# A change to a kernel

A Trainium2 kernel in raw Bass. Each change is traced through the code before it is run; then its result is given, and at the end why.

## The inputs

The reference program's inputs, by name, type and shape:

~~~text
x: float32 [2, 1024, 256]
ctx_1024: float32 [2, 77, 256]
L0_attn_Wq: float32 [256, 1024]
L0_attn_Wk: float32 [256, 1024]
L0_attn_Wv: float32 [256, 1024]
L0_attn_Wo: float32 [1024, 256]
L0_attn_W_feat: float32 [64, 128]
L0_xattn_Wq: float32 [256, 256]
L0_xattn_Wk: float32 [256, 256]
L0_xattn_Wv: float32 [256, 256]
L0_xattn_lambda_q1: float32 [8]
L0_xattn_lambda_q2: float32 [8]
L0_xattn_lambda_k1: float32 [8]
L0_xattn_lambda_k2: float32 [8]
L0_ffn_gate_w: float32 [16, 256]
L0_ffn_e_bias: float32 [16]
L0_ffn_gate_proj: float32 [16, 128, 256]
L0_ffn_up_proj: float32 [16, 128, 256]
L0_ffn_down_proj: float32 [16, 256, 128]
L0_ffn_shared_gate_w: float32 [128, 256]
L0_ffn_shared_up_w: float32 [128, 256]
L0_ffn_shared_down_w: float32 [256, 128]
~~~

## The kernel

This version passes the check below. Parts that the changes do not touch are left out, as marked.

~~~python
import itertools
from collections import deque
from contextlib import ExitStack
from functools import partial
import numpy as np
import concourse.bass as bass
from concourse import mybir
ALU = mybir.AluOpType
ACT = mybir.ActivationFunctionType
AX = mybir.AxisListType
F32 = mybir.dt.float32
F16 = mybir.dt.float16
I32 = mybir.dt.int32
U8 = mybir.dt.uint8
P = 128
B, S, D = 2, 1024, 256
CTX = 77
H, HD, NF = 16, 64, 128
PAIRS = H // 2
XHALVES, XD = 32, 8
XV = 16
NE, INTER, NGROUP, PER_GROUP, TOPK_GROUP, TOPK = 16, 128, 4, 4, 2, 4
SCALING = 2.5
LN_EPS = 1e-5
EPS = 1e-6 * NF
LAMBDA_INIT = 0.8
W_SCALE = 64.0
TB = 512
NT = TB // P
NBLK = B * S // TB
BLK_PER_BATCH = S // TB
KD = D // P
V1 = HD + 1
GH = 4
NG = XHALVES // GH
GN = GH * CTX
GC = 3
CHUNKS = NG * GC
RING = 2 * GC
LAG = 4
STAGED = 3
MAX_SCALE = 64.0
GV = GH * (XV + 1)
EXPERTS = NE + 1
GU = 2 * D
FW = GU + D
ROOT_STEPS = 12
DENSE = NBLK - 1
GROUPS = ((0, 1, 2),)
NGRP = len(GROUPS)
GROUP_OF = {b: g for g, blocks in enumerate(GROUPS) for b in blocks}
TOKENS = [len(blocks) * TB for blocks in GROUPS]
REGION = [t + P for t in TOKENS]
TILES = [2 * -(-(t * TOPK // P + NE - 1) // 2) for t in TOKENS]
PAIRS_OF = [t // 2 for t in TILES]
FIRST_BLOCKS = GROUPS[0][:-1]
LOADED = 16
ROUND = 1.5 * 2 ** 23
EARLY = (len(FIRST_BLOCKS) * TB * TOPK - NE * (P - 1)) // P // LOADED * LOADED
TABLES = ((0, EARLY), (EARLY, TILES[0]))
SPARE = [t - n * TOPK // P for t, n in zip(TILES, TOKENS)]
ROWS = [NE * r + s * P for r, s in zip(REGION, SPARE)]
TILE_BASE = [sum(TILES[:g]) for g in range(NGRP)]
PAIR_BASE = [sum(PAIRS_OF[:g]) for g in range(NGRP)]
PER_E, PER_R = 4, 2
RW = D + 2 * NE
NOWHERE = TOPK * max(TOKENS)
NOWHERES = NE + max(SPARE)
XG, YB, YG = 8, 3, 3
DR = 3
WROW = 64
COLS = 64
PIECE = 512
UP, DOWN = 2, 4
def weighs(b, last_chunk):
    return [("weigh", b, m) for g in range(NG) if last_chunk == GC * g + GC - 1 for m in (2 * g, 2 * g + 1)]
ATT = dict(project=(-2.194, -1.194), turn_keys=(1.648, 2.648), q_features=0.8, k_features=0.9, attend=(1.6999, 2.6999),
           state=(2.7, 3.7), output=(3.7, 4.7), turn_output=5.629, values_0=-0.391, values_1=0.185)
CHAIN = dict(first=3.86, first_d=0.011, out=4.03, out_d=0.204, norm1=4.79, turn=5.51, queries=5.52, scores=6.373,
# ... lines 80 to 86 left out
HOLD = dict(values=0.285, project=0.65, turn_keys=0.342, q_features=0.754, state=0.5, attend=0.427, turn_output=0.51,
# ... lines 88 to 91 left out
MISC = dict(clear_d=0.6, values=0.6, values_d=0.05, split=-0.8, split_d=0.2, context=0.5, keys=4.126, tail=8.0, setup=-0.661, setup_d=1.0, load_x=2.087, split_x=-5.327, load_stream=12.607,
# ... lines 93 to 95 left out
    def put(when, kind, b, n):
        jobs.append((when, len(jobs), (kind, b, n)))
# ... lines 98 to 185 left out
END = dict(first=-4.321, first_d=0.2, out=-3.608, out_d=0.617, norm1=-0.273, turn=-0.263, queries=-0.064,
# ... lines 187 to 190 left out
def tile_time(k):
    early = EARLY // 2
    return END["early"] + k * END["early_d"] if k < early else END["late"] + (k - early) * END["late_d"]
def end_jobs(put_at, at):
    def put(when, kind, b, n):
        put_at(at + when, kind, b, n)
# ... lines 197 to 219 left out
CHAIN_KINDS = ("project_first", "project_out", "norm1", "turn_stream", "queries", "scores", "turn_maxima", "probs",
               "weigh", "norm2", "turn_cross", "gate", "shared_up", "shared_down", "route")
def job_bank(kind, b, n):
    if kind == "weigh":
        return (kind, b, n // 2)
    if kind == "project first":
        return ("project out", b, n)
    if kind == "project out":
        return (kind, b, n // 2)
    return (kind, b, n)
ON_PSUM = ("values", "project", "turn keys", "q features", "state", "attend", "turn output", "k features", "output",
# ... lines 231 to 233 left out
KEY_BANK, VALUE_BANK = 6, 7
FIRST_BANKS = NT
TOTAL_BANKS = (6, 7)
# ... lines 237 to 241 left out
    for i, (when, (kind, b, n)) in enumerate(timed):
# ... lines 243 to 247 left out
        elif kind in ON_PSUM:
# ... lines 249 to 261 left out
LATER = dict(
# ... lines 263 to 267 left out
def engine_order(timed, engine):
    later = LATER[engine]
    def when(i):
        at, (kind, b, n) = timed[i]
        name = kind.replace(" ", "_")
        if b == DENSE and name in CHAIN_KINDS:
            name += "_last"
        return at + later.get(name, 0.0), i
    return [timed[i][1] for i in sorted(range(len(timed)), key=when)]
class Signal:
    def __init__(self, sem, per, unit, base=0):
        self.sem, self.per, self.unit, self.base = sem, per, unit, base
    def after(self, base, per):
        return Signal(self.sem, per, self.unit, base)
    def __call__(self, block, n):
        return self.sem, self.base + (block * self.per + n) * self.unit
def decoder_layer(nc, x, xT, ctxT, wq, wk, wv, wo, wfeat, xwqT, xwkT, xwvT, lam_q1, lam_q2, lam_k1,
                  lam_k2, gate_wT, e_bias, ffn_w, out):
    with ExitStack() as stack:
        def sb(name, shape, dt=F32):
            return stack.enter_context(nc.sbuf_tensor(name, shape, dt))
        def signal(name, per=1, unit=1):
            return Signal(stack.enter_context(nc.semaphore(name)), per, unit)
        TIMED = schedule()
        ORDER = {engine: engine_order(TIMED, engine) for engine in LATER}
        LATE = set(ORDER["scalar"][ORDER["scalar"].index(("gate", DENSE, 0)) + 1:])
        w_qkv = sb("w_qkv", [P, 3 * 2 * KD * H * HD], F16)
        WN = 2 * KD * H * HD
# ... lines 296 to 307 left out
        before_g = sb("before_g", [P, NGROUP, NGROUP], F16)
        count_i = sb("count_i", [P, TOPK], I32)
        count = sb("count", [P, TOPK])
        tile_i = sb("tile_i", [P, 1], I32)
        tile_f = sb("tile_f", [P, 1])
        pack_e = sb("pack_e", [P, max(TILES) // PER_E])
        pack_r = sb("pack_r", [P, max(TILES) // PER_R])
        pick = sb("pick", [WROW + NE, NE], F16)
        shift = sb("shift", [P, NT])
        start_i = sb("start_i", [P, NGRP, NE], I32)
        start = sb("start", [P, NGRP, NE])
        zero_row = sb("zero_row", [P, D + NE + NOWHERES])
        nowhere_i = sb("nowhere_i", [P, NOWHERES], I32)
        token_i = sb("token_i", [P, NT], I32)
        token_4 = sb("token_4", [P, NT, 1])
        bias = sb("bias", [P, NE])
        lam_in = sb("lam_in", [P, 4, XD])
        lam_prod = sb("lam_prod", [P, 2, XD])
        lam_sum = sb("lam_sum", [P, 2])
# ... lines 327 to 331 left out
        row_mem = sb("rows", [P, 2, NT, RW])
        stream = row_mem[:, :, :, 0:D]
        late_mem = sb("late_mem", [P, 3072])
        qk_mem = sb("qk", [P, 2 * 2 * 4 * TB], F16)
# ... lines 336 to 340 left out
        def carve(mem, pos, cols):
            pos[0] += cols
            return mem[:, pos[0] - cols:pos[0]]
# ... lines 344 to 365 left out
        st = sb("st", [P, NT, 6])
        mv = sb("mv", [P, NT, 2])
        rstd = sb("rstd", [P, NT, 1])
        root_v = sb("root_v", [P, NT, 1])
        root_a = sb("root_a", [P, NT, 1])
        acc = sb("acc", [P, NT, D])
        sh_w = sb("sh_w", [P, 2, FW], F16)
# ... lines 373 to 416 left out
        TE, TR = sum(TILES) // PER_E, sum(TILES) // PER_R
# ... lines 418 to 435 left out
        VEXT = XV * (XV + 1)
# ... lines 437 to 464 left out
        banks = [stack.enter_context(nc.psum_tensor(f"ps{i}", [P, 512], F32)) for i in range(8)]
        BANK = allot(TIMED)
        def bank_of(kind, b, n):
            return banks[BANK[job_bank(kind, b, n)]]
        high_rows = (slice(0, HD), slice(HD, P))
        def stream_cols(j):
            return slice(2 * P * j, 2 * P * (j + 1))
        kb_scr = nc.dram_tensor("kb_blocks", [P, KD, 2, GN], F16, kind="Internal").ap()
        up_scr = nc.dram_tensor("up_split", [2, P, NE, GU], F16, kind="Internal").ap()
        down_scr = nc.dram_tensor("down_split", [2, P, NE, D], F16, kind="Internal").ap()
        xk_scr = nc.dram_tensor("xk_blocks", [B, 96, NG, GN], F16, kind="Internal").ap()
        xv_scr = nc.dram_tensor("xv_blocks", [B, P, NG, GC, GV], F32, kind="Internal").ap()
        sum_scr = nc.dram_tensor("sums", [NBLK, P, NT, D], F32, kind="Internal").ap()
        rows_in = [nc.dram_tensor(f"rows_in{g}", [ROWS[g], RW], F32, kind="Internal").ap() for g in range(NGRP)]
        rows_out = [nc.dram_tensor(f"rows_out{g}", [NOWHERE + NOWHERES * P, D], F32, kind="Internal").ap() for g in range(NGRP)]
        consts = signal("consts")
        banks_clear = signal("banks_clear"); v_ones = signal("v_ones"); zeros_v = signal("zeros_v")
        c_loaded = signal("c_loaded", 1, 16)
        ctx_loaded = signal("ctx_loaded", 1, 16)
# ... lines 484 to 497 left out
        x0_high = signal("x_high"); x0_low = signal("x_low")
        x_high, x_low = x0_high.after(KD - 1, 1), x0_low.after(KD - 1, 1)
        v_kept = signal("v_kept", 2 * NT)
        p_low = signal("p_low", H); p_sq = signal("p_sq", H)
# ... lines 502 to 514 left out
        xk_const = signal("xk_const"); weighed = signal("weighed", 2 * NG)
        xo_kept = signal("xo_kept", NG); xo_sum = signal("xo_sum", NG); xo_added = signal("xo_added", NG)
        normed = [signal(f"normed{i}", NT) for i in range(3)]
        dve_step = signal("dve_step")
        x2_turned = signal("x2_turned", 2); x2_high = signal("x2_high", 2); x2_low = signal("x2_low", 2)
        gl_done = signal("gl_done"); gl_exp = signal("gl_exp");
        su_done = signal("su_done", 2); s_tanh = signal("s_tanh"); s_act = signal("s_act"); s_hid = signal("s_hid")
        s_high = signal("s_high"); s_low = signal("s_low"); sd_done = signal("sd_done", 2)
        summed = signal("summed", 2)
        wide_ident = signal("wide_ident")
        mask_ready = signal("mask_ready"); px_done = signal("px_done"); slots_ready = signal("slots_ready")
        px_kept = signal("px_kept")
        scattered = [signal(f"scattered{b}", NT * TOPK, 16) for b in range(NBLK)]
        sum_stored = signal("sum_stored", 1, 16); table_ready = signal("table_ready")
        cleared = [signal(f"cleared{b}", 1, 16) for b in GROUPS[0]]
        e_loaded = signal("e_loaded", 1, 16)
        t_turned = signal("t_turned"); t_high = signal("t_high"); t_low = signal("t_low")
        t_up = signal("t_up"); t_tanh = signal("t_tanh"); t_hid = signal("t_hid")
        t_hhigh = signal("t_hhigh"); t_hlow = signal("t_hlow")
# ... lines 534 to 546 left out
        for half in range(2):
# ... lines 548 to 554 left out
            if half == 0:
                FEAT_PIECE = len(pieces)
                pieces.append((None, None, None, full_stage[:, 0:NF]))
        FIRST_V, FIRST_Q, FIRST_K, LAST_V, LAST_Q, LAST_K = 1, 3, 5, 8, 10, 12
        QKV_PIECES = len(pieces) - 1
# ... lines 560 to 567 left out
        LATE_PIECES = len(pieces) - QKV_PIECES - 1
        w_loaded = [signal(f"loaded{n}", 1, 16) for n in range(len(pieces))]
        yg_loaded = [w_loaded[XG + r].after(16, 1) for r in range(YG)]
        xg_loaded = [w_loaded[r].after(32 if r == FEAT_PIECE else 16, 2) for r in range(XG)]
        def piece_stage(n):
            like, mem = pieces[n][1], pieces[n][3]
            return mem.rearrange("p (k n) -> p k n", k=like.shape[1]) if len(like.shape) == 3 else mem
        def value_turn(b, n):
            return NT * (n % 2) + n // 2 + 1
        def split_to(e):
            return sh_w[:, :, :] if e == 0 else fs_out[:, e % 2, :, :]
        def loaded(engine, table, most):
            _, values = nc.values_load_multi_w_load_instructions(
                table, engines=[engine], min_val=0, max_val=most,
                skip_runtime_bounds_check_because="counts of tokens bound the row, a minimum bounds the expert")
            return values
        def pair_id(grp, k):
            return PAIR_BASE[grp] + k
        CONSTS = 14 + NGRP + 11 + PER_E + PER_R + 2
        block = stack.enter_context(nc.Block())
        @block.sync
        def _(sp):
            def load_piece(n):
                if n == FEAT_PIECE:
                    for parity in range(2):
                        rows = slice(HD * parity, HD * parity + HD)
                        sp.dma_start(pieces[n][3][rows, :], wfeat).then_inc(w_loaded[n].sem, 16)
                else:
                    sp.dma_start(piece_stage(n), pieces[n][0]).then_inc(w_loaded[n].sem, 16)
# ... lines 597 to 615 left out
            def load_context(b):
                sp.dma_start(xk[0:96, :, 0:GN], xk_scr[b]).then_inc(xkv_placed.sem, 16)
                sp.dma_start(xv[:, :, :, :], xv_scr[b]).then_inc(xkv_placed.sem, 16)
# ... lines 619 to 656 left out
            for n, v in enumerate((lam_q1, lam_k1, lam_q2, lam_k2)):
                sp.dma_start(lam_in[:, n, :], v.partition_broadcast(P)).then_inc(c_loaded.sem, 16)
            sp.dma_start(bias[:, :], e_bias.partition_broadcast(P)).then_inc(c_loaded.sem, 16)
            sp.wait_ge(*zeros_v(0, 2))
            for b in range(B):
# ... lines 662 to 666 left out
            for kind, b, n in ORDER["sync"]:
# ... lines 668 to 689 left out
                elif kind == "load stream":
                    if b >= 2:
                        sp.wait_ge(*scattered[b - 2](0, NT * TOPK))
                        sp.wait_ge(*summed(b - 2, 2))
                    sp.dma_start(stream[:, b % 2, :, :], x[:, b, :, :]).then_inc(xin_loaded.sem, 16)
                elif kind == "load context":
                    if b + BLK_PER_BATCH < NBLK + 1 and b > 0:
# ... lines 697 to 766 left out
                elif kind == "norm3":
                    sp.wait_ge(*normed[2](b, NT))
                    done = acc[:, :, :] if b == NBLK - 1 else sums[b % 2]
                    sp.dma_start(out[:, b, :, :], done).then_inc(out_stored[b % 2].sem, 16)
# ... lines 771 to 773 left out
        def _(pool):
# ... lines 775 to 832 left out
            def key_blocks(m):
                part = xk[:, 2 * m:2 * m + 2, :]
                pool.memset(part, 0.0).then_inc(xk_const.sem, 1)
                pool.wait_ge(*xk_const(0, 2 * m + 1))
                own = part[:, :, 0:GN].rearrange("p g (j n) -> p g j n", j=GH)
                pool.affine_select(out=own, in_=own, compare_op=ALU.not_equal, fill=-MAX_SCALE,
                                   base=-96 - 2 * m * GH, pattern=[[-GH, 2], [-1, GH], [0, CTX]],
                                   channel_multiplier=1).then_inc(xk_const.sem, 1)
            for kind, b, n in ORDER["gpsimd"]:
                if kind == "setup" and 4 <= n < 4 + NG // 2:
                    key_blocks(n - 4)
                elif kind == "project":
                    pool.wait_ge(*p_sq(b, n + 1))
                    parts = qk[:, n % 2, n // 2 % 2, :, :]
                    pool.tensor_tensor(parts[:, 3, :], square[:, n % 2, :], parts[:, 2, :],
                                       ALU.subtract).then_inc(p_sql.sem, 1)
                elif kind == "weigh" and n % 2 == 1:
                    g = n // 2
                    pool.wait_ge(*xo_kept(b, g + 1))
                    pool.tensor_tensor(xsum[:, g % 2, :, :], xterm[:, g % 2, :, 0, :],
                                       xterm[:, g % 2, :, 1, :], ALU.add).then_inc(xo_sum.sem, 1)
                    pool.wait_ge(*xo_sum(b, g + 1))
                    cols = slice(32 * g, 32 * g + 32)
                    pool.tensor_tensor(stream[:, b % 2, :, cols], stream[:, b % 2, :, cols],
                                       xsum[:, g % 2, :, :].rearrange("p (c h) d -> p c (h d)", c=NT),
                                       ALU.add).then_inc(xo_added.sem, 1)
                elif kind == "dispatch":
                    if n == 0:
                        pool.wait_ge(*slots_ready(b, 1))
# ... lines 862 to 880 left out
                elif kind == "dense keep":
                    pool.wait_ge(*dn_high(0, n + 1))
                    pool.tensor_tensor(dense_hT[:, n % DR, 1, :], dense_h[:, n % DR, :], dense_hT[:, n % DR, 0, :],
                                       ALU.subtract).then_inc(dn_low.sem, 1)
        @block.scalar
        def _(act):
            def keep_values(b, n):
                act.wait_ge(*v_done(b, value_turn(b, n)))
                if b:
                    act.wait_ge(*o_done(b - 1, H // 2 * (n % 2 + 1)))
                act.activation(v1[:, n // 2, H // 2 * (n % 2):H // 2 * (n % 2 + 1), 0:HD],
                               bank_of("values", b, n)[:, :].rearrange("p (h d) -> p h d", d=HD), ACT.Copy,
                               scale=1 / W_SCALE).then_inc(v_kept.sem, 1)
            def split_piece(n):
                if n == FEAT_PIECE:
                    act.wait_ge(*w_loaded[n](0, 2))
                    act.activation(w_feat_high[:, :], pieces[n][3], ACT.Copy).then_inc(w_high.sem, 1)
                else:
                    act.wait_ge(*w_loaded[n](0, 1))
                    act.activation(pieces[n][1], piece_stage(n), ACT.Copy, scale=W_SCALE).then_inc(w_high.sem, 1)
            def setup(s):
                if 1 <= s < 1 + LATE_PIECES:
# ... lines 903 to 906 left out
                if 1 <= s <= EXPERTS:
# ... lines 908 to 911 left out
                    act.activation(split_to(e)[:, 0, :], fs_in[:, e % 2, :], ACT.Copy,
                                   scale=W_SCALE).then_inc(fs_high.sem, 1)
            for k in range(KD):
                act.wait_ge(*xs_first[k](0, 1))
# ... lines 916 to 922 left out
            for kind, b, n in ORDER["scalar"]:
# ... lines 924 to 930 left out
                elif kind == "project":
# ... lines 932 to 936 left out
                    act.activation(square[:, n % 2, :], bank[:, :], ACT.Square,
                                   scale=1 / W_SCALE).then_inc(p_high.sem, 1)
                    act.wait_ge(*p_high(b, n + 1))
                    act.activation(parts[:, 2, :], square[:, n % 2, :], ACT.Copy).then_inc(p_sq.sem, 1)
# ... lines 941 to 964 left out
                elif kind == "queries":
                    act.wait_ge(*xq_done(b, n + 1))
                    if b:
                        act.wait_ge(*xq_placed(b - 1, 12))
                    act.activation(xq_hl[:, 0, n, :], bank[:, :], ACT.Copy, scale=1 / W_SCALE).then_inc(xq_high.sem, 1)
                    if n == KD - 1:
                        act.wait_ge(*xq_high(b, KD))
# ... lines 972 to 984 left out
                elif kind == "gate":
                    act.wait_ge(*gl_done(b, 1))
                    if b:
                        act.wait_ge(*mask_ready(b - 1, 1))
                    act.activation(ge[:, :], bank[:, 0:NT * NE], ACT.Exp, scale=-1 / W_SCALE).then_inc(gl_exp.sem, 1)
                elif kind == "shared up" and n == 0:
                    if b == DENSE:
                        act.wait_ge(*att_kept(NBLK - 1, H))
                        act.activation(ident_w, ident[:, :], ACT.Copy, scale=W_SCALE).then_inc(wide_ident.sem, 1)
                    act.wait_ge(*su_done(b, 1))
                    if b:
                        act.wait_ge(*sd_done(b - 1, 2))
                    if (kind, b, n) in LATE:
                        act.activation(hid_s, bank[:, :], ACT.Silu, scale=1 / W_SCALE).then_inc(s_tanh.sem, 1)
                    else:
                        act.activation(hid_s, bank[:, :], ACT.Tanh, scale=0.5 / W_SCALE).then_inc(s_tanh.sem, 1)
                elif kind == "shared up":
                    act.wait_ge(*s_hid(b, 1))
# ... lines 1003 to 1009 left out
                elif kind == "tile up":
# ... lines 1011 to 1014 left out
                    if (kind, b, n) in LATE:
                        act.activation(hid[:, i % 3, :], bank[:, 0:2 * P], ACT.Silu, scale=1 / W_SCALE
                                       ).then_inc(t_tanh.sem, 1)
                    else:
                        act.activation(hid[:, i % 3, :], bank[:, 0:2 * P], ACT.Tanh, scale=0.5 / W_SCALE
                                       ).then_inc(t_tanh.sem, 1)
                elif kind == "tile keep":
# ... lines 1022 to 1026 left out
                elif kind == "tile down":
# ... lines 1028 to 1037 left out
                    for j in range(2):
# ... lines 1039 to 1041 left out
                        last = act.activation(yb[:, i % YB, j, :], bank[:, D * j:D * j + D], ACT.Copy,
                                              scale=xg[:, i % XG, j, bass.ds(e + D, 1)])
                    last.then_inc(t_kept.sem, 1)
                elif kind == "weights":
                    act.wait_ge(*dw_turned(0, 1))
                    act.activation(wT[:, :], bank[0:WROW + NE, :], ACT.Copy).then_inc(dw_high.sem, 1)
                elif kind == "dense gate":
                    act.wait_ge(*dn_gate(0, n + 1))
                    if n >= DR:
                        act.wait_ge(*dn_low(0, n - DR + 1))
                    act.activation(dense_h[:, n % DR, :], bank[:, :], ACT.Silu, scale=1 / W_SCALE).then_inc(dn_act.sem, 1)
                elif kind == "dense keep":
                    act.wait_ge(*dn_hid(0, n + 1))
                    if n >= DR:
                        act.wait_ge(*dn_down(0, n - DR + 1))
                    act.activation(dense_hT[:, n % DR, 0, :], dense_h[:, n % DR, :], ACT.Copy).then_inc(dn_high.sem, 1)
                elif kind == "norm3" and b < NBLK - 1:
                    act.wait_ge(*centred(0, b + 1))
                    for c in range(NT):
                        act.activation(sums[b % 2][:, c, :], sums[b % 2][:, c, :], ACT.Identity, scale=rstd[:, c, :],
                                       bias=shift[:, c:c + 1]).then_inc(normed[2].sem, 1)
        @block.vector
        def _(dve):
            dve.memset(neg_half[:, :], -0.5).then_inc(v_ones.sem, 1)
            dve.memset(w_feat_low[:, :, :], 0.0).then_inc(zeros_v.sem, 1)
            for bank in (KEY_BANK, VALUE_BANK):
                dve.memset(banks[bank][:, :], 0.0).then_inc(banks_clear.sem, 1)
            dve.memset(xv[:, :, :, :], 0.0).then_inc(zeros_v.sem, 1)
            def split_x(b):
                dve.wait_ge(*xs_loaded(b, 1))
                if b >= 2:
                    dve.wait_ge(*v_done(b - 2, 2 * NT))
                    dve.wait_ge(*p_done(b - 2, H))
                dve.tensor_copy(x_split[:, b % 2, 0, :, :], x_stage[:, :, :]).then_inc(x_high.sem, 1)
                dve.wait_ge(*x_high(b, 1))
                dve.tensor_tensor(x_split[:, b % 2, 1, :, :], x_stage[:, :, :], x_split[:, b % 2, 0, :, :],
                                  ALU.subtract).then_inc(x_low.sem, 1)
            def split_low(n):
                _, high, low, _ = pieces[n]
                dve.wait_ge(*w_high(0, n + 1))
                dve.scalar_tensor_tensor(low, piece_stage(n), W_SCALE, high, ALU.mult,
                                         ALU.subtract).then_inc(w_low.sem, 1)
            def setup(s):
                if s == 0:
# ... lines 1086 to 1095 left out
                if s in (1, 2):
                    for n in (2 * s - 2, 2 * s - 1):
# ... lines 1098 to 1105 left out
                        dve.tensor_tensor(kb_hl[:, n, 1, :], flat_full, kb_hl[:, n, 0, :],
                                          ALU.subtract).then_inc(kb_low.sem, 1)
                if 1 <= s < 1 + LATE_PIECES:
                    split_low(QKV_PIECES + s)
# ... lines 1110 to 1115 left out
                if s == 2 + LATE_PIECES:
                    dve.wait_ge(*lam_exped(0, 1))
                    dve.tensor_tensor(lam_sum[:, 0:1], lam_exp[:, 1:2], lam_exp[:, 0:1], ALU.subtract
                                      ).then_inc(lam_step.sem, 1)
                    dve.wait_ge(*lam_step(0, 3))
# ... lines 1121 to 1136 left out
                if 1 <= s <= EXPERTS:
                    e = s - 1
                    dve.wait_ge(*fs_high(0, e + 1))
                    dve.scalar_tensor_tensor(split_to(e)[:, 1, :], fs_in[:, e % 2, :], W_SCALE,
                                             split_to(e)[:, 0, :], ALU.mult, ALU.subtract).then_inc(fs_low.sem, 1)
            steps = [0]
            def mark(ins):
                steps[0] += 1
                ins.then_inc(dve_step.sem, 1)
                return steps[0]
            def step_done(step):
                dve.wait_ge(*dve_step(0, step))
            def marked():
                dve.wait_ge(*dve_step(0, steps[0]))
            def link(ins):
                mark(ins)
                marked()
            def denominators(b, n):
                o = bank_of("output", b, n)[:, 0:NT * V1].rearrange("p (c v) -> p c v", v=V1)
                dve.wait_ge(*o_done(b, n + 1))
                return mark(dve.tensor_scalar(den[:, n % 2, :, :], o[:, :, HD:V1], EPS, None, ALU.add))
            def reciprocals(n, den_at):
                step_done(den_at)
                return mark(dve.reciprocal(rec[:, n % 2, :, :], den[:, n % 2, :, :]))
            def attended(b, n, rec_at):
                o = bank_of("output", b, n)[:, 0:NT * V1].rearrange("p (c v) -> p c v", v=V1)
                step_done(rec_at)
                dve.tensor_tensor(y[:, n // 2 % 2, :, HD * (n % 2):HD * (n % 2) + HD], o[:, :, 0:HD],
                                  rec[:, n % 2, :, :].to_broadcast([P, NT, HD]), ALU.mult).then_inc(o_kept.sem, 1)
# ... lines 1166 to 1187 left out
                if b % 2 == 0:
                    step_done(at)
                    dve.tensor_tensor(state[:, n, :], r[:, 2, :], bank[:, 3 * V1:4 * V1], ALU.add
                                      ).then_inc(run_ready.sem, 1)
            def totals(c):
                return banks[TOTAL_BANKS[c // 2]][:, D * (c % 2):D * (c % 2) + D]
            def statistics(c, data):
                link(dve.bn_stats(st[:, c, :], data))
                mark(dve.bn_aggr(mv[:, c, :], st[:, c, :]))
            def inverse_root(times=1.0):
                v, a, r = root_v[:, :, 0], root_a[:, :, 0], rstd[:, :, 0]
                link(dve.tensor_scalar(v, mv[:, :, 1], LN_EPS * times ** 2, None, ALU.add))
                link(dve.tensor_scalar(r.bitcast(I32), v.bitcast(I32), -0.5, float(0x5F3759DF), ALU.mult, ALU.add))
                link(dve.tensor_tensor(a, r, r, ALU.mult))
                link(dve.scalar_tensor_tensor(a, a, -0.5 * 0.375, v, ALU.mult, ALU.mult))
                link(dve.scalar_tensor_tensor(r, a, 1.5 * 0.375, r, ALU.add, ALU.mult))
                link(dve.tensor_tensor(a, r, r, ALU.mult))
                link(dve.scalar_tensor_tensor(a, a, 64 / 9, v, ALU.mult, ALU.mult))
                link(dve.scalar_tensor_tensor(a, a, -10 / 3, a, ALU.add, ALU.mult))
                link(dve.scalar_tensor_tensor(r, a, 5.0, r, ALU.add, ALU.mult))
            def normalize(which, b, data):
                marked()
                inverse_root()
                for c in range(NT):
                    dve.tensor_scalar(data[:, c, :], data[:, c, :], mv[:, c, 0:1], rstd[:, c, :], ALU.subtract,
                                      ALU.mult).then_inc(normed[which].sem, 1)
            f = "p t e -> p (t e)"
            def ranks(v, gt, eq, before, n, rank):
                other = v.unsqueeze(2).to_broadcast([P, NT, n, n])
                own = v.unsqueeze(3).to_broadcast([P, NT, n, n])
                mark(dve.tensor_tensor(gt, other, own, ALU.is_gt))
                link(dve.tensor_tensor(eq, other, own, ALU.is_equal))
                link(dve.tensor_tensor(eq, eq, before.unsqueeze(1).to_broadcast([P, NT, n, n]), ALU.mult))
                link(dve.tensor_tensor(gt, gt, eq, ALU.add))
                link(dve.tensor_reduce(rank, gt.rearrange("p t i j -> p (t i) j"), AX.X, ALU.add))
            def routing(b, part):
                if part == 0:
# ... lines 1225 to 1227 left out
                    link(dve.tensor_tensor(choice[:, :, :], score[:, :, :],
                                           bias[:, :].unsqueeze(1).to_broadcast([P, NT, NE]), ALU.add))
                    two = choice[:, :, :].rearrange("p t (g q i) -> p (t g) q i", g=NGROUP, i=2)
                    mark(dve.tensor_tensor(g_max[:, :, :], two[:, :, :, 0], two[:, :, :, 1], ALU.max))
# ... lines 1232 to 1243 left out
                elif part == 2:
                    for t in range(NT):
                        mark(dve.max(top[:, t, :], masked[:, t, :]))
                    marked()
                    fourth = top[:, :, TOPK - 1:TOPK].to_broadcast([P, NT, NE])
                    mark(dve.tensor_tensor(above, masked[:, :, :], fourth, ALU.is_gt))
# ... lines 1250 to 1257 left out
                    dve.tensor_scalar(mask[:, :, :], outside, -1.0, 1.0, ALU.mult, ALU.add).then_inc(mask_ready.sem, 1)
                    if b != DENSE:
                        dve.wait_ge(*mask_ready(b, 1))
                        link(dve.tensor_tensor_scan(so_far.rearrange(f), carry[:, :, :].rearrange(f),
                                                    mask[:, :, :].rearrange(f), 0.0, ALU.mult, ALU.add))
                        link(dve.scalar_tensor_tensor(e_rank[:, :, :], outside, float(NE), so_far, ALU.mult, ALU.add))
                else:
# ... lines 1265 to 1268 left out
                    link(dve.reciprocal(w_rec[:, :], w_sum[:, :]))
                    scaling = SCALING if b == DENSE else SCALING / W_SCALE
                    link(dve.tensor_scalar(w_rec2[:, :, 0], w_rec[:, :], scaling, None, ALU.mult))
                    wide = w_rec2[:, :, :].to_broadcast([P, NT, NE])
                    if b == DENSE:
                        dve.memset(w_pair[:, :, NE:WROW], 0.0)
                        dve.tensor_tensor(w_pair[:, :, 0:NE], chosen[:, :, :], wide, ALU.mult)
# ... lines 1276 to 1328 left out
            for k in range(KD):
                dve.wait_ge(*x0_high(0, k + 1))
                dve.tensor_tensor(x_split[:, 0, 1, k, :], x_stage[:, k, :], x_split[:, 0, 0, k, :], ALU.subtract
                                  ).then_inc(x0_low.sem, 1)
                split_low(k)
            for n in range(KD, FEAT_PIECE):
                split_low(n)
            dve.memset(v1[:, :, :, HD:V1], 1.0).then_inc(v_ones.sem, 1)
            dve.memset(zero_row[:, :], 0.0).then_inc(v_ones.sem, 1)
            dve.memset(gap_of[:, :], 0.0).then_inc(v_ones.sem, 1)
            dve.wait_ge(*w_high(0, FEAT_PIECE + 1))
            dve.wait_ge(*zeros_v(0, 2))
            for head, rows in enumerate(high_rows):
                last = dve.tensor_tensor(w_feat_low[rows, head, :], pieces[FEAT_PIECE][3][rows, :],
                                         w_feat_high[rows, :], ALU.subtract)
            last.then_inc(w_low.sem, 1)
            for kind, b, n in ORDER["vector"]:
# ... lines 1346 to 1352 left out
                elif kind == "project":
                    parts = qk[:, n % 2, n // 2 % 2, :, :]
                    dve.wait_ge(*p_high(b, n + 1))
                    dve.scalar_tensor_tensor(parts[:, 1, :], bank[:, :], 1 / W_SCALE, parts[:, 0, :],
                                             ALU.mult, ALU.subtract).then_inc(p_low.sem, 1)
                elif kind == "attend":
                    dve.wait_ge(*att_done(b, n + 1))
# ... lines 1360 to 1369 left out
                elif kind == "turn output":
                    dve.wait_ge(*yt_high(b, n + 1))
                    dve.tensor_tensor(yT[:, 1, n, :], bank[:, :], yT[:, 0, n, :], ALU.subtract).then_inc(yt_low.sem, 1)
                elif kind == "project out":
                    if n == 0:
                        dve.wait_ge(*xin_loaded(b, 1))
                    dve.wait_ge(*wo_done(b, n // 2 + 1))
                    dve.scalar_tensor_tensor(stream[:, b % 2, n, :], bank[:, D * (n % 2):D * (n % 2) + D], 1 / W_SCALE, stream[:, b % 2, n, :],
                                             ALU.mult, ALU.add).then_inc(x1_added.sem, 1)
                    dve.wait_ge(*x1_added(b, n + 1))
                    statistics(n, stream[:, b % 2, n, :])
                elif kind == "norm1":
                    normalize(0, b, stream[:, b % 2, :, :])
                elif kind == "turn stream":
                    dve.wait_ge(*x1_high(b, n + 1))
                    dve.tensor_tensor(x1T[:, 1, :, stream_cols(n)], bank[:, :].rearrange("p (k t) -> p k t", k=KD),
                                      x1T[:, 0, :, stream_cols(n)], ALU.subtract).then_inc(x1_low.sem, 1)
                elif kind == "queries":
                    dve.wait_ge(*xq_high(b, n + 1))
                    dve.scalar_tensor_tensor(xq_hl[:, 1, n, :], bank[:, :], 1 / W_SCALE, xq_hl[:, 0, n, :],
                                             ALU.mult, ALU.subtract).then_inc(xq_low.sem, 1)
                elif kind == "scores":
                    c, g = n // NG, n % NG
# ... lines 1393 to 1407 left out
                    if b or g >= 2:
                        dve.wait_ge(*xo_sum(b, g - 1))
                    dve.tensor_tensor(xterm[:, g % 2, :, :, :].rearrange("p h i d -> p (h i) d"),
                                      o[:, :, 0:XV], xrec[:, g % 2, :, :].to_broadcast([P, XV, XV]),
                                      ALU.mult).then_inc(xo_kept.sem, 1)
                elif kind == "norm2":
                    dve.wait_ge(*xo_added(b, NG))
                    for c in range(NT):
                        statistics(c, stream[:, b % 2, c, :])
                    normalize(1, b, stream[:, b % 2, :, :])
                elif kind == "turn cross":
                    dve.wait_ge(*x2_high(b, n + 1))
                    dve.tensor_tensor(x2T[:, 1, :, stream_cols(n)], bank[:, :].rearrange("p (k t) -> p k t", k=KD),
                                      x2T[:, 0, :, stream_cols(n)], ALU.subtract).then_inc(x2_low.sem, 1)
                elif kind == "route":
                    routing(b, n)
                elif kind == "shared up" and n == 0 and (kind, b, n) in LATE:
                    pass
                elif kind == "shared up" and n == 0:
                    dve.wait_ge(*s_tanh(b, 1))
                    dve.scalar_tensor_tensor(hid_s, hid_s, 1.0, bank[:, :], ALU.add, ALU.mult).then_inc(s_act.sem, 1)
                elif kind == "shared up":
# ... lines 1430 to 1438 left out
                    dve.wait_ge(*s_high(b, 1))
                    dve.tensor_tensor(hT_s[:, 1, :], hid_s, hT_s[:, 0, :], ALU.subtract).then_inc(s_low.sem, 1)
                elif kind == "shared down" and b < DENSE:
                    if b:
                        dve.wait_ge(*sum_stored(b - 1, 1))
                    dve.wait_ge(*sd_done(b, n + 1))
                    for k in range(2):
                        c = 2 * n + k
                        last = dve.scalar_tensor_tensor(acc[:, c, :], bank[:, D * k:D * k + D], 1 / W_SCALE,
                                                        stream[:, b % 2, c, :], ALU.mult, ALU.add)
                    last.then_inc(summed.sem, 1)
                elif kind == "prefix":
# ... lines 1451 to 1453 left out
                elif kind == "tile turn":
                    i = pair_id(b, n)
                    dve.wait_ge(*t_high(0, i + 1))
                    dve.tensor_tensor(xgT[:, i % 3, 1, :], bank[:, :], xgT[:, i % 3, 0, :], ALU.subtract
                                      ).then_inc(t_low.sem, 1)
                elif kind == "tile up":
# ... lines 1460 to 1469 left out
                elif kind == "tile keep":
                    i = pair_id(b, n)
                    dve.wait_ge(*t_hhigh(0, i + 1))
                    dve.tensor_tensor(hidT[:, i % 3, 1, :], hid[:, i % 3, :], hidT[:, i % 3, 0, :], ALU.subtract
                                      ).then_inc(t_hlow.sem, 1)
                elif kind == "pack":
# ... lines 1476 to 1481 left out
                elif kind == "weights":
                    dve.wait_ge(*dw_high(0, 1))
                    dve.tensor_tensor(wT[WROW:, :], bank[WROW:WROW + NE, :], wT[WROW:, :], ALU.subtract
                                      ).then_inc(dw_low.sem, 1)
                elif kind == "dense up":
# ... lines 1487 to 1509 left out
                elif kind == "norm3" and b < NBLK - 1:
                    if b:
                        dve.wait_ge(*normed[2](b - 1, NT))
                    marked()
                    inverse_root()
                    dve.scalar_tensor_tensor(shift[:, :], mv[:, :, 0], -1.0, rstd[:, :, 0], ALU.mult, ALU.mult
                                             ).then_inc(centred.sem, 1)
                elif kind == "norm3":
                    dve.wait_ge(*normed[2](b - 1, NT))
                    dve.wait_ge(*sum_stored(b - 1, 1))
                    marked()
                    inverse_root(W_SCALE)
                    for c in range(NT):
                        dve.tensor_scalar(acc[:, c, :], totals(c), mv[:, c, 0:1], rstd[:, c, :], ALU.subtract,
                                          ALU.mult).then_inc(normed[2].sem, 1)
        @block.tensor
        def _(pe):
            expert_of = {}
            unaddressed = deque()
            def byte_of(b, n, j, width):
                return pe.snap(expert_of[b, n, j] * (2 * width))
            def up_weights(b, n, j, part, k, a):
                first = 2 * (D * k + P * part)
                return e_bytes[a][:, bass.ds(byte_of(b, n, j, GU) + first, 2 * P)].bitcast(F16)
            def down_weights(b, n, j, a):
                return d_bytes[a][:, bass.ds(byte_of(b, n, j, D), 2 * D)].bitcast(F16)
            def address_ahead():
                if unaddressed:
                    pe.lower_ap(unaddressed.popleft()(), for_matmul_weights=True)
            def three_pass(dst, lhs, rhs, first=True, last=True, ahead=True):
                for n, (i, j) in enumerate(((0, 0), (0, 1), (1, 0))):
                    ins = pe.matmul(dst, lhs(i), rhs(j), start=first and n == 0, stop=last and n == 2)
                    if ahead:
                        address_ahead()
                return ins
            def by_columns(dst, lhs, rhs, start, stop):
                for at in range(0, P, COLS):
                    ins = pe.matmul(dst[at:at + COLS, :], lhs[:, at:at + COLS], rhs, start=start, stop=stop)
                return ins
# ... lines 1549 to 1570 left out
            for kind, b, n in ORDER["tensor"]:
# ... lines 1572 to 1624 left out
                elif kind in ("q features", "k features"):
                    w = int(kind == "k features")
                    parts = qk[:, w, n // 2 % 2, :, :]
                    if (b, n, w) == (0, 0, 0):
                        pe.wait_ge(*w_low(0, FEAT_PIECE + 1))
                        pe.wait_ge(*v_ones(0, 4))
                    pe.wait_ge(*p_low(b, n + w + 1))
                    pe.wait_ge(*p_sql(b, n + w + 1))
# ... lines 1633 to 1698 left out
                        pe.wait_ge(*yt_low(b, PAIRS))
                    if n % 2 == 0:
                        for k in range(2):
                            c = n + k
                            last = three_pass(bank[:, D * k:D * k + D], lambda i: yT[:, i, PAIRS - 1, P * c:P * c + P],
                                              lambda j: w_o[:, j, PAIRS - 1, :], False, k == 1)
                        last.then_inc(wo_done.sem, 1)
                        free[index] = [x1_added(b, n + 2)]
                elif kind == "turn stream":
                    pe.wait_ge(*normed[0](b, 2 * n + 2))
                    for k in range(KD):
                        for c in range(2):
                            last = pe.transpose(bank[:, P * (2 * k + c):P * (2 * k + c) + P],
                                                stream[:, b % 2, 2 * n + c, P * k:P * k + P], ident[:, :])
                    last.then_inc(x1_turned.sem, 1)
                    free[index] = [x1_high(b, n + 1), x1_low(b, n + 1)]
                elif kind == "queries":
                    if n == 0:
                        pe.wait_ge(*x1_high(b, 2))
# ... lines 1718 to 1722 left out
                    free[index] = [xq_high(b, n + 1), xq_low(b, n + 1)]
                elif kind == "scores" and b == DENSE:
                    if n == 0:
                        pe.wait_ge(*xq_high(b, KD))
# ... lines 1727 to 1753 left out
                elif kind == "probs":
                    if n == 0:
                        pe.wait_ge(*mx_spread(b, 1))
                        if b == DENSE:
                            pe.wait_ge(*xq_placed(b, 12))
                    g, chunk = n // GC, n % GC
# ... lines 1760 to 1766 left out
                        pe.wait_ge(*pr_exp(b, GC * (g + 1)))
                    for c in (2 * half, 2 * half + 1):
                        for chunk, at, end in ((1, 0, GV), (0, 0, 2 * (XV + 1)), (2, 3 * (XV + 1), GV)):
                            last = by_columns(bank[:, GV * c + at:GV * c + end],
                                              prob[:, (GC * g + chunk) % RING, P * c:P * c + P],
                                              xv[:, g, chunk, at:end], chunk == 1, chunk == 2)
                    last.then_inc(weighed.sem, 1)
                    free[index] = [xo_kept(b, g + 1)]
                elif kind == "turn cross":
                    pe.wait_ge(*normed[1](b, 2 * n + 2))
                    for k in range(KD):
                        for c in range(2):
                            last = pe.transpose(bank[:, P * (2 * k + c):P * (2 * k + c) + P],
                                                stream[:, b % 2, 2 * n + c, P * k:P * k + P], ident[:, :])
                    last.then_inc(x2_turned.sem, 1)
                    free[index] = [x2_high(b, n + 1), x2_low(b, n + 1)]
                elif kind == "gate":
                    pe.wait_ge(*x2_high(b, 2))
                    pe.wait_ge(*x2_low(b, 2))
# ... lines 1786 to 1792 left out
                    for k in range(KD):
                        cols = slice(D * k + P * n, D * k + P * n + P)
                        last = three_pass(bank[:, :], lambda i: sh_w[:, i, cols], lambda j: x2T[:, j, k, :],
                                          k == 0, k == KD - 1)
                    last.then_inc(su_done.sem, 1)
                    free[index] = [s_hid(b, 1) if n else s_tanh(b, 1) if (kind, b, n) in LATE else s_act(b, 1)]
                elif kind == "shared down" and b == DENSE:
                    if n == 0:
                        pe.wait_ge(*wide_ident(0, 1))
                    pe.wait_ge(*normed[1](b, 2 * n + 2))
                    pe.matmul(bank[:, :].rearrange("p (c d) -> p c d", c=2), ident_w, stream[:, b % 2, 2 * n:2 * n + 2, :],
                              start=True, stop=False)
                    if n == 0:
                        pe.wait_ge(*s_high(b, 1))
                        pe.wait_ge(*s_low(b, 1))
                    for t in range(2):
                        c = 2 * n + t
                        last = three_pass(bank[:, D * t:D * t + D], lambda i: hT_s[:, i, P * c:P * c + P],
                                          lambda j: sh_w[:, j, GU:FW], False, False)
# ... lines 1812 to 1917 left out
def kernel(x, ctx_1024, L0_attn_Wq, L0_attn_Wk, L0_attn_Wv, L0_attn_Wo, L0_attn_W_feat, L0_xattn_Wq, L0_xattn_Wk,
# ... lines 1919 to 1923 left out
    def with_shared(shared, experts):
        return np.concatenate([np.asarray(shared)[None], np.asarray(experts)], 0)
    def by_rows(w):
        w = np.swapaxes(w, -1, -2)
        return w.reshape(EXPERTS, KD, P, INTER).transpose(0, 2, 1, 3)
# ... lines 1929 to 1932 left out
    def in_turn(rows):
        rows = np.array(rows).reshape(B * S // (2 * P), 2, 2, P // 2, D)
        rows[:, 1] = rows[:, 1, ::-1].copy()
        return rows
# ... lines 1937 to 1950 left out
    args = {name: nc.dram_tensor(name, a.shape, mybir.dt.from_np(a.dtype), kind="ExternalInput").ap()
            for name, a in arrays.items()}
    args["out"] = nc.dram_tensor("out", (P, NBLK, NT, D), F32, kind="ExternalOutput").ap()
# ... lines 1954 to 1957 left out
~~~

## The check

Each version is built for the chip and then run in the instruction-level simulator with its race detector on. The run must end, and the outputs must be finite and agree with the reference within bounds. A version can fail by a data race, a semaphore race, a deadlock, NaN or inf, wrong values, a read of memory that it has not written, or a refusal by the build. The simulator fills memory that was never written with NaN and refuses most reads of bytes that still belong to an earlier tile.

## Change 1, to the kernel above

~~~diff
--- before.py
+++ after.py
@@ -314,6 +314,7 @@
         pack_r = sb("pack_r", [P, max(TILES) // PER_R])
         pick = sb("pick", [WROW + NE, NE], F16)
         shift = sb("shift", [P, NT])
+        last_rstd, last_shift = (sb(name, [P, 2, NT, 1]) for name in ("last_rstd", "last_shift"))
         start_i = sb("start_i", [P, NGRP, NE], I32)
         start = sb("start", [P, NGRP, NE])
         zero_row = sb("zero_row", [P, D + NE + NOWHERES])
@@ -521,7 +522,8 @@
         su_done = signal("su_done", 2); s_tanh = signal("s_tanh"); s_act = signal("s_act"); s_hid = signal("s_hid")
         s_high = signal("s_high"); s_low = signal("s_low"); sd_done = signal("sd_done", 2)
         summed = signal("summed", 2)
-        wide_ident = signal("wide_ident")
+        last_normed = signal("last_normed", 2); wide_ident = last_normed.after(4, 1)
+        last_centred = v_ones.after(1, 2)
         mask_ready = signal("mask_ready"); px_done = signal("px_done"); slots_ready = signal("slots_ready")
         px_kept = signal("px_kept")
         scattered = [signal(f"scattered{b}", NT * TOPK, 16) for b in range(NBLK)]
@@ -849,6 +851,8 @@
                 elif kind == "weigh" and n % 2 == 1:
                     g = n // 2
                     pool.wait_ge(*xo_kept(b, g + 1))
+                    if b == DENSE and g == 0:
+                        pool.wait_ge(*last_normed(0, 2))
                     pool.tensor_tensor(xsum[:, g % 2, :, :], xterm[:, g % 2, :, 0, :],
                                        xterm[:, g % 2, :, 1, :], ALU.add).then_inc(xo_sum.sem, 1)
                     pool.wait_ge(*xo_sum(b, g + 1))
@@ -1055,6 +1059,13 @@
                     if n >= DR:
                         act.wait_ge(*dn_down(0, n - DR + 1))
                     act.activation(dense_hT[:, n % DR, 0, :], dense_h[:, n % DR, :], ACT.Copy).then_inc(dn_high.sem, 1)
+                elif kind in ("norm1", "norm2") and b == DENSE:
+                    which = 0 if kind == "norm1" else 1
+                    act.wait_ge(*last_centred(0, which + 1))
+                    for c in range(NT // 2, NT):
+                        act.activation(stream[:, b % 2, c, :], stream[:, b % 2, c, :], ACT.Identity,
+                                       scale=last_rstd[:, which, c, :], bias=last_shift[:, which, c, :]
+                                       ).then_inc(last_normed.sem, 1)
                 elif kind == "norm3" and b < NBLK - 1:
                     act.wait_ge(*centred(0, b + 1))
                     for c in range(NT):
@@ -1194,8 +1205,8 @@
             def statistics(c, data):
                 link(dve.bn_stats(st[:, c, :], data))
                 mark(dve.bn_aggr(mv[:, c, :], st[:, c, :]))
-            def inverse_root(times=1.0):
-                v, a, r = root_v[:, :, 0], root_a[:, :, 0], rstd[:, :, 0]
+            def inverse_root(times=1.0, root=rstd):
+                v, a, r = root_v[:, :, 0], root_a[:, :, 0], root[:, :, 0]
                 link(dve.tensor_scalar(v, mv[:, :, 1], LN_EPS * times ** 2, None, ALU.add))
                 link(dve.tensor_scalar(r.bitcast(I32), v.bitcast(I32), -0.5, float(0x5F3759DF), ALU.mult, ALU.add))
                 link(dve.tensor_tensor(a, r, r, ALU.mult))
@@ -1205,6 +1216,15 @@
                 link(dve.scalar_tensor_tensor(a, a, 64 / 9, v, ALU.mult, ALU.mult))
                 link(dve.scalar_tensor_tensor(a, a, -10 / 3, a, ALU.add, ALU.mult))
                 link(dve.scalar_tensor_tensor(r, a, 5.0, r, ALU.add, ALU.mult))
+            def normalize_half(which, data):
+                marked()
+                root = last_rstd[:, which, :, :]
+                inverse_root(root=root)
+                dve.scalar_tensor_tensor(last_shift[:, which, :, 0], mv[:, :, 0], -1.0, root[:, :, 0], ALU.mult, ALU.mult
+                                         ).then_inc(last_centred.sem, 1)
+                for c in range(NT // 2):
+                    dve.tensor_scalar(data[:, c, :], data[:, c, :], mv[:, c, 0:1], root[:, c, :], ALU.subtract,
+                                      ALU.mult).then_inc(normed[which].sem, 1)
             def normalize(which, b, data):
                 marked()
                 inverse_root()
@@ -1379,7 +1399,10 @@
                     dve.wait_ge(*x1_added(b, n + 1))
                     statistics(n, stream[:, b % 2, n, :])
                 elif kind == "norm1":
-                    normalize(0, b, stream[:, b % 2, :, :])
+                    if b == DENSE:
+                        normalize_half(0, stream[:, b % 2, :, :])
+                    else:
+                        normalize(0, b, stream[:, b % 2, :, :])
                 elif kind == "turn stream":
                     dve.wait_ge(*x1_high(b, n + 1))
                     dve.tensor_tensor(x1T[:, 1, :, stream_cols(n)], bank[:, :].rearrange("p (k t) -> p k t", k=KD),
@@ -1414,7 +1437,10 @@
                     dve.wait_ge(*xo_added(b, NG))
                     for c in range(NT):
                         statistics(c, stream[:, b % 2, c, :])
-                    normalize(1, b, stream[:, b % 2, :, :])
+                    if b == DENSE:
+                        normalize_half(1, stream[:, b % 2, :, :])
+                    else:
+                        normalize(1, b, stream[:, b % 2, :, :])
                 elif kind == "turn cross":
                     dve.wait_ge(*x2_high(b, n + 1))
                     dve.tensor_tensor(x2T[:, 1, :, stream_cols(n)], bank[:, :].rearrange("p (k t) -> p k t", k=KD),
@@ -1705,7 +1731,7 @@
                         last.then_inc(wo_done.sem, 1)
                         free[index] = [x1_added(b, n + 2)]
                 elif kind == "turn stream":
-                    pe.wait_ge(*normed[0](b, 2 * n + 2))
+                    pe.wait_ge(*(last_normed(0, 2) if b == DENSE and n else normed[0](b, 2 * n + 2)))
                     for k in range(KD):
                         for c in range(2):
                             last = pe.transpose(bank[:, P * (2 * k + c):P * (2 * k + c) + P],
@@ -1773,7 +1799,7 @@
                     last.then_inc(weighed.sem, 1)
                     free[index] = [xo_kept(b, g + 1)]
                 elif kind == "turn cross":
-                    pe.wait_ge(*normed[1](b, 2 * n + 2))
+                    pe.wait_ge(*(last_normed(1, 2) if b == DENSE and n else normed[1](b, 2 * n + 2)))
                     for k in range(KD):
                         for c in range(2):
                             last = pe.transpose(bank[:, P * (2 * k + c):P * (2 * k + c) + P],
@@ -1799,7 +1825,7 @@
                 elif kind == "shared down" and b == DENSE:
                     if n == 0:
                         pe.wait_ge(*wide_ident(0, 1))
-                    pe.wait_ge(*normed[1](b, 2 * n + 2))
+                    pe.wait_ge(*(last_normed(1, 2) if b == DENSE and n else normed[1](b, 2 * n + 2)))
                     pe.matmul(bank[:, :].rearrange("p (c d) -> p c d", c=2), ident_w, stream[:, b % 2, 2 * n:2 * n + 2, :],
                               start=True, stop=False)
                     if n == 0:
~~~

### Trace

1. The diff, hunk by hunk.
- `last_rstd, last_shift`: two new SBUF buffers, `[P, 2, NT, 1]` F32.
- `last_normed = signal("last_normed", 2)` is new. `wide_ident` becomes `last_normed.after(4, 1)`. `last_centred = v_ones.after(1, 2)` reuses the semaphore of `v_ones`.
- gpsimd `weigh`: a wait on `last_normed(0, 2)` at `b == DENSE`, `g == 0`.
- scalar: new `norm1`/`norm2` branch for DENSE, normalizing `stream` columns c = 2, 3.
- vector: `inverse_root` takes a `root` argument; new `normalize_half` does c = 0, 1; both norms at DENSE call it.
- tensor: `turn stream`, `turn cross` and `shared down` with n = 1 at DENSE wait on `last_normed` in place of `normed`.

2. Space and operands. Each new buffer is 2·4·1·4 = 32 bytes per partition, so growth is negligible. `scale=last_rstd[:, which, c, :]` and `bias=last_shift[:, which, c, :]` are `[P, 1]` F32 operands in SBUF. The Trainium skill on ScalarE allows scale and bias as per-partition pointer operands of an ACTIVATE, so the instruction is legal. The formula x·rstd − mean·rstd matches the vector form.

3. Values of `last_normed`. `Signal.__call__` returns `base + (block * per + n) * unit`. `last_normed(0, 2)` is 2 and `last_normed(1, 2)` is 1·2+2 = 4. The scalar branch increments once for c = 2 and once for c = 3, giving 1, 2 for norm1 and 3, 4 for norm2. `wide_ident(0, 1)` is 4+1 = 5, and its increment is in `shared up` n = 0 at DENSE on the same engine. Could it come before norm2 on the scalar queue? In dataflow the shared expert works on x2T, which follows norm2; `schedule` is left out, so exact places are not guessed. The counts are consistent.

4. Values of `normed`. At DENSE b = 2, `normed[0](2, 2)` is 2·4+2 = 10. Two earlier blocks give 8, and `normalize_half` adds 2, giving 10. The n = 0 waits are met. The n = 1 waits, which would have needed 12, are moved to `last_normed`. The printed tensor waits agree with the new counts.

5. Does the n = 1 transpose see all its data? It reads `stream[:, 0, 2:4, ...]`, written by the scalar engine, and waits `last_normed(0, 2)` = 2. That covers both scalar writes. `turn cross` and `shared down` n = 1 wait for 4 in the same way. The gpsimd add in `weigh` writes every c of the stream; at g = 0 it waits for 2, and later groups follow on the same queue. The vector half was ordered before through the transposes and queries that feed `xo_kept`. These are closed by the named waits.

6. `normalize_half` on the vector engine. `marked()` waits for all statistics, `inverse_root` chains every step through `link`, and the last `link` waits for `r`. `last_shift` is then written with `.then_inc(last_centred.sem, 1)`. So the increment follows the completed `last_rstd` and signals a complete `last_shift`. The producer side is sound.

7. The consumer: `act.wait_ge(*last_centred(0, which + 1))`. `after(1, 2)` gives `Signal(v_ones.sem, 2, 1, base=1)`. The call gives 1 + 0 + 1 = 2 for norm1 and 1 + 0 + 2 = 3 for norm2. How many increments does the `v_ones` semaphore have before that? The vector stream has:
- `dve.memset(neg_half[:, :], -0.5).then_inc(v_ones.sem, 1)`: value 1.
- `dve.memset(v1[:, :, :, HD:V1], 1.0).then_inc(v_ones.sem, 1)`: value 2.
- `dve.memset(zero_row[:, :], 0.0).then_inc(v_ones.sem, 1)`: value 3.
- `dve.memset(gap_of[:, :], 0.0).then_inc(v_ones.sem, 1)`: value 4.
All four stand before `for kind, b, n in ORDER["vector"]`. The tensor engine confirms the total with `pe.wait_ge(*v_ones(0, 4))` in the first `q features`.

8. So the increments of `normalize_half` raise the semaphore to 5 and 6, while the scalar waits ask for 2 and 3. Both are met in setup by the memsets of `v1` and `zero_row`. The sibling `wide_ident` uses base 4 for its 4 earlier increments; here base 1 does not match the 4 earlier ones. The wait orders nothing that belongs to block 2.

9. Does anything else order the scalar activation after the vector root? The path from vector norm1 to scalar runs through `normed[0]`, then the transposes, then `x1_turned`, which serves the scalar's `turn stream`. The base times are `norm1=-0.273`, `turn=-0.263`, so norm1 comes first before the `LATER` offsets, which are left out and not altered. With norm1 ahead of the turn, the scalar queue has not yet waited for `x1_turned` of this block.

10. What the early activation touches. It reads and overwrites `stream[:, 0, 2, :]` and `stream[:, 0, 3, :]`. The vector engine writes the same bytes in `project out` (`x1_added`) and reads them in `dve.bn_stats(st[:, c, :], data)`. It reads `last_rstd[:, 0, 2:4, :]` and `last_shift[:, 0, 2:4, :]`, which the vector engine writes in `inverse_root` and `normalize_half`. The architecture page of the Trainium skill says the engines run in parallel and are ordered only by semaphores. The `last_rstd` and `last_shift` pairs have no ordering wait.

11. Norm2 repeats it: the wait for 3 is met at setup, and the activation can meet the gpsimd adds on `stream` and the vector's `bn_stats`.

12. Is it a semaphore race instead? All increments of this semaphore come from the vector queue in a fixed order, and the wait for 2 is always met by the same memset. The semaphore is deterministic; only its meaning is wrong. A hang is not suggested, since the wait passes too easily. If the activation truly runs first, `last_rstd` is still unwritten and NaN would enter the stream, so E or G are the rival symptoms. The unordered access to `last_rstd` is what the race detector sees.

13. Forecast: the version fails at the DENSE norm1 on the scalar engine. `last_centred` has a base too small for the four setup increments, so scalar and vector access `last_rstd` and `last_shift` with no order between them. A data race is expected first, with NaN from unwritten `last_rstd` as the next possibility.

Verdict before the run: it fails with a data race (chance of passing: 4 in 100).

### Result

The version read memory that it had not written, or went out of bounds.

~~~text
RuntimeError: Attempt to read data for sbuf tensor last_shift (id: 28) accessed memory that's uninitialized
~~~

## Trying a fix

Steps 7 and 8 found it: base 1 lets setup increments satisfy the waits. The uninitialized `last_shift` read is the scalar bias, the step 12 symptom with that buffer in place of `last_rstd`. The repair must supply the four earlier `v_ones` increments as the base.

~~~diff
--- before.py
+++ after.py
@@ -524,5 +524,5 @@
         summed = signal("summed", 2)
         last_normed = signal("last_normed", 2); wide_ident = last_normed.after(4, 1)
-        last_centred = v_ones.after(1, 2)
+        last_centred = v_ones.after(4, 2)
         mask_ready = signal("mask_ready"); px_done = signal("px_done"); slots_ready = signal("slots_ready")
         px_kept = signal("px_kept")
~~~

With base 4 the two scalar waits ask for 5 and 6, which only the two `normalize_half` increments supply, each after its root and shift are written. No space is added. The remaining risks are a further `v_ones` increment on a left-out line, and a scalar order in which norm1 or norm2 stands ahead of work that the vector norm needs, which would now deadlock. Both seem unlikely. Chance of passing: 88 in 100.

The patched version passed the check.

The pass confirms that base 4 holds each scalar activation behind its own `normalize_half` and that the order does not deadlock. The patch cures the fault and keeps the split of the norms. The two risks in the forecast concern left-out lines. "The step 12 symptom" is loose to the point of error: step 12 expects NaN to "enter the stream", whereas the simulator refused the read. The patched version was not run on a chip.

## Why change 1 failed

The rule comes from the code: `Signal.__call__` adds the count to `base`, so for a signal with unit 1 whose calls count n from 1, the base of a shared semaphore, together with `block * per` of the first block that uses the signal, has to come to the number of increments made before the signal's own. Here that block is 0, so the base alone must be 4. Before the change no such wait was needed at `DENSE`: `normalize` kept the root and all four column blocks on the vector queue, with `link` between the steps.

On hardware the result could be wrong too. The Trainium skill's architecture overview says that engines run in parallel and only semaphores order them, so the activation could use stale scale and bias on the stream.

The trace in hindsight. Steps 7 and 8 found the cause. Step 4 took `DENSE` for block 2, but `NBLK` is 2048 / 512 = 4, so `DENSE` is 3: `normed[0](3, 2)` is 14, three earlier blocks give 12, and the old n = 1 wait would have needed 16. Step 8's "block 2" and the `stream[:, 0, ...]` of steps 5 and 10 carry the same slip; they should read block 3 and `stream[:, 1, ...]`. The counts still agree, so the conclusions of those steps stand.

Step 13 chose the wrong symptom: "A data race is expected first, with NaN from unwritten `last_rstd` as the next possibility." It assumed without checking that the race detector would report before the read of unwritten bytes. `last_rstd` and `last_shift` are new buffers whose only printed writers are `inverse_root(root=root)` and the `last_shift` line in `normalize_half`. A wait met at setup lets their first read precede their first write, and the check lists such a read as its own failure.

Step 12 also erred in saying that NaN from unwritten bytes would enter the stream, and step 13 in keeping NaN as the only alternative; the read itself is refused. The letters "E or G" in step 12 are not explained in the text. Both steps named `last_rstd` alone as unwritten, whereas the message names `last_shift`; the printed code does not show which operand is tested first. The unordered `stream` accesses of step 11 are real hazards of the same wait; the waits of 5 and 6 in the patched version order the activation after the vector statistics.

To carry over. When a new signal with unit 1, called with n from 1, reuses a semaphore through `after(base, per)`, count every earlier increment of that semaphore and compare it with the base plus the share of the first block used: `x_high` has the base `KD - 1` because its first block is 1. If the wait is met too early and guards a buffer's first write, expect a read of unwritten memory as well as a race.
